# A change to a kernel

A Trainium2 kernel in Tile for eight cores. Each change is traced through the code before it is run; then its result is given, and at the end why.

## The inputs

From the reference program:

~~~python
kernel_name = 'mk_seq_postln_d1_jaxref_r8_63142f'
~~~

The reference program's inputs, by name, type and shape, before any split over the cores:

~~~text
L0_attn_x: bfloat16 [16, 512, 128]
L0_attn_Wq: bfloat16 [128, 128]
L0_attn_bq: bfloat16 [128]
L0_attn_Wk: bfloat16 [128, 128]
L0_attn_bk: bfloat16 [128]
L0_attn_Wv: bfloat16 [128, 128]
L0_attn_bv: bfloat16 [128]
L0_attn_Wo: bfloat16 [128, 128]
L0_attn_bo: bfloat16 [128]
L0_ffn_Wg: bfloat16 [128, 8]
L0_ffn_We: bfloat16 [8, 128, 128]
L0_ffn_be: bfloat16 [8, 128]
~~~

## The kernel

This version passes the check below.

~~~python
import numpy as np
import ml_dtypes
from contextlib import ExitStack
import concourse.bass as bass
from concourse import mybir
BF = mybir.dt.bfloat16
F32 = mybir.dt.float32
AF = mybir.ActivationFunctionType
OP = mybir.AluOpType
AX = mybir.AxisListType
ET = mybir.EngineType
bf16 = ml_dtypes.bfloat16
def input_shard_spec():
    return {"L0_attn_x": (("core_a", "core_b", "hbm"), None, None)}
def _consts():
    c = {}
    I = np.eye(128, dtype=np.float32)
    R = np.zeros((128, 128), np.float32)
    for h in range(16):
        for d in range(8):
            if d < 4:
                R[h * 8 + d + 4, h * 8 + d] = -1.0
            else:
                R[h * 8 + d - 4, h * 8 + d] = 1.0
    C = I - 1.0 / 128
    row0 = np.zeros((128, 128), np.float32)
    row0[0] = 1.0
    c["mats"] = np.concatenate([I, R], 1).astype(bf16)
    c["mats2"] = np.concatenate([C, np.zeros((128, 8)), np.full((128, 1), 1 / 128, np.float32), row0], 1).astype(bf16)
    theta = 1250.0 ** (-2.0 * np.arange(4) / 8)
    pos = np.arange(1, 513)
    ang = theta[:, None].astype(np.float32) * pos[None, :].astype(np.float32)
    cos = np.tile(np.cos(ang), (32, 1))
    sin = np.tile(np.sin(ang), (32, 1))
    s = 1 / np.sqrt(8.0)
    cs = np.stack([cos * s, sin * s, cos, sin], 1).astype(bf16)
    c["cs"] = np.stack([cs[:, :, :256], cs[:, :, 256:]], 0)
    km = np.zeros((128, 16), np.float32)
    for p in range(128):
        km[p, p // 8] = 1
    c["km"] = km
    return c
def kernel(tc, ins, outs):
    nc = tc.nc
    K = _consts()
    x, out = ins["L0_attn_x"], outs[0]
    d_mats = nc.inline_tensor(K["mats"], name="c_mats")
    d_mats2 = nc.inline_tensor(K["mats2"], name="c_mats2")
    d_cs = nc.inline_tensor(K["cs"], name="c_cs")
    d_km = nc.inline_tensor(K["km"], name="c_km")
    W = {k: ins["L0_attn_" + k] for k in ("Wq", "Wk", "Wv", "Wo", "bq", "bk", "bv", "bo")}
    with ExitStack() as es:
        cp = es.enter_context(tc.sbuf_pool(name="const", bufs=1))
        wk = es.enter_context(tc.sbuf_pool(name="work", bufs=2))
        sm = es.enter_context(tc.sbuf_pool(name="small", bufs=2))
        pp = es.enter_context(tc.sbuf_pool(name="ptiles", bufs=22))
        U = [(0, 0, (0, 1)), (0, 1, (0, 1)), (1, 0, (0, 1)), (1, 1, (0,)), (1, 1, (1,))]
        ps_s = es.enter_context(tc.psum_pool(name="ps_s", bufs=2))
        ps_o = es.enter_context(tc.psum_pool(name="ps_o", bufs=1))
        ps_m = es.enter_context(tc.psum_pool(name="ps_m", bufs=3))
        mats = cp.tile([128, 256], BF, name="mats")
        ident, rotm = mats[:, 0:128], mats[:, 128:256]
        M = cp.tile([128, 265], BF, name="M")
        cen, row0 = M[:, 0:128], M[:, 137:265]
        xs = [cp.tile([128, 2, 128], BF, name=f"xs{u}") for u in range(4)]
        w_sb = {k: cp.tile([128, 128], BF, name="w" + k) for k in ("Wq", "Wk", "Wv", "Wo")}
        cs = [cp.tile([128, 4, 256], BF, name=f"cs{i}") for i in range(2)]
        km = cp.tile([128, 16], F32, name="km")
        we = cp.tile([128, 8, 128], BF, name="we")
        bcol = {k: cp.tile([128, 1], BF, name="c" + k) for k in ("bq", "bk", "bv", "bo")}
        beS = cp.tile([128, 2, 128], BF, name="beS")
        def ldx(eng, u):
            eng.dma_start(out=xs[u][:], in_=x[u // 2, (u % 2) * 256:(u % 2) * 256 + 256].rearrange("(t p) d -> p t d", p=128))
        def ldb(eng, k):
            eng.dma_start(out=bcol[k][:], in_=W[k].rearrange("(p o) -> p o", o=1))
        nc.sync.dma_start(out=mats[:], in_=d_mats[:, :])
        nc.scalar.dma_start(out=w_sb["Wq"][:], in_=W["Wq"][:, :])
        ldx(nc.sync, 0)
        nc.scalar.dma_start(out=w_sb["Wk"][:], in_=W["Wk"][:, :])
        ldb(nc.sync, "bq")
        ldb(nc.scalar, "bk")
        nc.scalar.preload_act_table_set("natural_log_exp_and_others")
        nc.sync.dma_start(out=cs[0][:], in_=d_cs[0])
        nc.sync.dma_start(out=km[:], in_=d_km[:, :])
        nc.sync.dma_start(out=w_sb["Wv"][:], in_=W["Wv"][:, :])
        ldx(nc.sync, 1)
        nc.sync.dma_start(out=cs[1][:], in_=d_cs[1])
        ldx(nc.sync, 2)
        ldx(nc.sync, 3)
        nc.sync.dma_start(out=M[:], in_=d_mats2[:, :])
        nc.sync.dma_start(out=M[:, 128:136], in_=ins["L0_ffn_Wg"][:, :])
        nc.sync.dma_start(out=w_sb["Wo"][:], in_=W["Wo"][:, :])
        ldb(nc.sync, "bv")
        ldb(nc.sync, "bo")
        va = [cp.tile([128, 2, 16, 9], BF, name=f"va{u}") for u in range(4)]
        kM = [cp.tile([128, 16, 256], BF, name=f"kM{u}") for u in range(4)]
        onesm = cp.tile([128, 512], BF, name="onesm")
        nc.vector.memset(onesm[:], 1.0)
        nc.gpsimd.memset(va[0][:], 1.0)
        nc.gpsimd.memzero(kM[2][:])
        nc.gpsimd.memset(va[2][:], 1.0)
        nc.gpsimd.memset(va[1][:], 1.0)
        nc.gpsimd.memzero(kM[1][:])
        nc.gpsimd.memset(va[3][:], 1.0)
        nc.gpsimd.memzero(kM[3][:])
        nc.gpsimd.dma_start(out=we[:], in_=ins["L0_ffn_We"].rearrange("e d h -> d e h"))
        nc.gpsimd.memzero(beS[:])
        for i in range(2):
            nc.gpsimd.dma_start(out=beS[8 * i:8 * i + 8, i, :], in_=ins["L0_ffn_be"][:, :])
        epsc = cp.tile([128, 2], F32, name="epsc")
        nc.vector.memset(epsc[:, 0:1], 1e-5)
        nc.vector.memset(epsc[:, 1:2], 1e-10)
        dpad = [cp.tile([128, 128], BF, name=f"dpad{i}") for i in range(2)]
        for t in dpad:
            nc.gpsimd.memzero(t[:])
        brow = cp.tile([128, 138], BF, name="brow")
        nc.gpsimd.memzero(brow[:])
        wqT = cp.tile([128, 256], BF, name="wqT")
        wkT = cp.tile([128, 256], BF, name="wkT")
        wvT = cp.tile([128, 128], BF, name="wvT")
        woM = cp.tile([128, 138], BF, name="woM")
        brot = cp.tile([128, 2], F32, name="brot")
        bres = cp.tile([128, 1], F32, name="bres")
        csg = cp.tile([128, 8], F32, name="csg")
        xT = [cp.tile([128, 256], BF, name=f"xT{u}") for u in range(4)]
        qT = [cp.tile([128, 256], BF, name=f"qT{u}") for u in range(4)]
        oT = [cp.tile([128, 128 * len(u[2])], BF, name=f"oT{i}") for i, u in enumerate(U)]
        res = [cp.tile([128, len(u[2]), 128], BF, name=f"res{i}") for i, u in enumerate(U)]
        every = [cp.tile([128, 8, 128 * len(u[2])], BF, name=f"every{i}") for i, u in enumerate(U)]
        def mt(shape, dt=F32, nm="m"):
            return ps_m.tile(shape, dt, name=nm, tag="m")
        def wprep(k, dst, n, act):
            p = mt([128, 512])
            nc.tensor.matmul(p[:, :n], w_sb[k][:], mats[:, :n], start=True, stop=True)
            if act:
                nc.scalar.copy(dst[:], p[:, :n])
            else:
                nc.vector.tensor_copy(out=dst[:], in_=p[:, :n])
        def prep_late():
            p = mt([128, 512])
            nc.tensor.matmul(p[:, :137], w_sb["Wo"][:], M[:, :137], start=True, stop=True)
            nc.tensor.matmul(p[:, 256:264], onesm[:, :128], M[:, 128:136], start=True, stop=True)
            nc.vector.tensor_copy(out=woM[:, :137], in_=p[:, :137])
            nc.vector.tensor_copy(out=csg[:], in_=p[:, 256:264])
            yield
            yield
            p = mt([128, 512])
            nc.tensor.matmul(p[:1, :137], bcol["bo"][:], M[:, :137], start=True, stop=False)
            nc.tensor.matmul(p[:1, :137], bcol["bv"][:], woM[:, :137], start=False, stop=True)
            nc.vector.tensor_copy(out=brow[:1, :137], in_=p[:1, :137])
            p = mt([128, 512])
            nc.tensor.matmul(p[:, :1], cen, bcol["bo"][:], start=True, stop=False)
            nc.tensor.matmul(p[:, :1], woM[:, 0:128], bcol["bv"][:], start=False, stop=True)
            nc.vector.tensor_copy(out=bres[:], in_=p[:, :1])
            yield
        def xpose(w, act=False):
            p = mt([128, 2, 128], BF, "mt")
            for i in range(2):
                nc.tensor.transpose(p[:, i], xs[w][:, i], ident)
            nc.vector.tensor_copy(out=xT[w][:], in_=p[:].rearrange("a b c -> a (b c)"))
        def rope_mm(w, src):
            p = mt([128, 2, 256])
            for r in range(2):
                nc.tensor.matmul(p[:, r], src[:, r * 128:(r + 1) * 128], xT[w][:], start=True, stop=True)
            return p
        def rope_dve(w, p, dst, bk, bi, ci):
            t = wk.tile([128, 2, 256], BF, name="ropet")
            for r in range(2):
                bias = bcol[bk][:] if r == 0 else brot[:, bi:bi + 1]
                nc.vector.scalar_tensor_tensor(t[:, r], p[:, r], bias, cs[w % 2][:, ci + r], op0=OP.add, op1=OP.mult)
            nc.vector.tensor_add(dst, t[:, 0], t[:, 1])
        def vproj(w):
            p = mt([128, 2, 128])
            for kb in range(2):
                nc.tensor.matmul(p[:, kb], xT[w][:, kb * 128:(kb + 1) * 128], wvT[:], start=True, stop=True)
            nc.vector.tensor_copy(out=va[w][:, :, :, 0:8], in_=p[:].rearrange("p k (h d) -> p k h d", d=8))
        def proj_q(w):
            xpose(w)
            yield
            rope_dve(w, rope_mm(w, wqT), qT[w][:], "bq", 0, 0)
            yield
        def proj_k(w):
            kk = wk.tile([128, 256], BF, name="kk")
            rope_dve(w, rope_mm(w, wkT), kk[:], "bk", 1, 2)
            for h in range(16):
                nc.sync.dma_start(out=kM[w][8 * h:8 * h + 8, h], in_=kk[8 * h:8 * h + 8, :])
            yield
            vproj(w)
            yield
        def ffn(u, tail=False):
            b, H, qts = U[u]
            nt = len(qts)
            w = b * 2 + H
            o0 = qts[0] * 128
            xTu, oTu = xT[w][:, o0:o0 + 128 * nt], oT[u][:]
            p = mt([128, 512])
            nc.tensor.matmul(p[:, :128 * nt], cen, xTu, start=True, stop=False)
            nc.tensor.matmul(p[:, :128 * nt], woM[:, 0:128], oTu, start=False, stop=True)
            rcT = wk.tile([128, 256], BF, name="rcT")
            nc.vector.tensor_scalar(rcT[:, :128 * nt], p[:, :128 * nt], bres[:], None, op0=OP.add)
            rcv = rcT[:, :128 * nt].rearrange("d (p i) -> d i p", i=nt)
            xv = xTu.rearrange("d (p i) -> d i p", i=nt)
            ov = oTu.rearrange("d (p i) -> d i p", i=nt)
            yield
            r = mt([128, nt, 256])
            for i in range(nt):
                nc.tensor.matmul(r[:, i, :137], row0, brow[:, :137], start=True, stop=False)
                nc.tensor.matmul(r[:, i, :137], xv[:, i], M[:, :137], start=False, stop=False)
                nc.tensor.matmul(r[:, i, :137], ov[:, i], woM[:, :137], start=False, stop=True)
            B = [128, nt, 8]
            lg = sm.tile([128, 2, 8], F32, name="lg")[:, :nt]
            mean = sm.tile([128, 2], F32, name="mean")[:, :nt]
            st = sm.tile([128, 2, 6], F32, name="st")[:, :nt]
            mv = sm.tile([128, 2, 2], F32, name="mv")[:, :nt]
            for i in range(nt):
                nc.vector.bn_stats(st[:, i], r[:, i, 0:128])
            nc.vector.tensor_copy(out=mean, in_=r[:, :, 136])
            for i in range(nt):
                nc.vector.bn_aggr(mv[:, i], st[:, i])
            nc.vector.tensor_tensor(lg, csg[:].unsqueeze(1).to_broadcast(B), mean.unsqueeze(2).to_broadcast(B), op=OP.mult)
            nc.vector.tensor_tensor(lg, r[:, :, 128:136], lg, op=OP.subtract)
            yield
            lnv = sm.tile([128, 2], F32, name="lnv")[:, :nt]
            rstd = sm.tile([128, 2], F32, name="rstd")[:, :nt]
            std = sm.tile([128, 2], F32, name="std")[:, :nt]
            nc.scalar.activation(lnv, mv[:, :, 1], AF.Ln, bias=epsc[:, 0:1])
            nc.scalar.activation(rstd, lnv, AF.Exp, scale=-0.5)
            nc.scalar.activation(std, lnv, AF.Exp, scale=0.5)
            top = sm.tile([128, 2, 8], F32, name="top")[:, :nt]
            for i in range(nt):
                nc.vector.max(top[:, i], lg[:, i])
            e = sm.tile([128, 2, 8], F32, name="e")[:, :nt]
            for i in range(nt):
                nc.vector.tensor_scalar(e[:, i], lg[:, i], top[:, i, 0:1], rstd[:, i:i + 1], op0=OP.subtract, op1=OP.mult)
            yield
            ee = sm.tile([128, 2, 8], F32, name="ee")[:, :nt]
            nc.scalar.activation(ee, e, AF.Exp)
            em = sm.tile([128, 2, 8], F32, name="em")[:, :nt]
            den = sm.tile([128, 2], F32, name="den")[:, :nt]
            for i in range(nt):
                nc.vector.scalar_tensor_tensor(em[:, i], lg[:, i], top[:, i, 1:2], ee[:, i], op0=OP.is_ge, op1=OP.mult)
            nc.vector.reduce_sum(den, em, axis=AX.X)
            rden = sm.tile([128, 2], F32, name="rden")[:, :nt]
            nc.vector.reciprocal(rden, den)
            disp = sm.tile([128, 2, 8], F32, name="disp")[:, :nt]
            nc.vector.tensor_tensor(disp, em, rden.unsqueeze(2).to_broadcast(B), op=OP.mult)
            dp = dpad[u % 2]
            nc.vector.tensor_tensor(dp[:, 0:8 * nt].rearrange("p (a b) -> p a b", b=8), disp, std.unsqueeze(2).to_broadcast(B), op=OP.mult)
            yield
            prod = wk.tile([128, 2, 8, 128], BF, name="prod")
            for i in range(nt):
                for eh in range(2):
                    p = mt([128, 4, 128])
                    nc.tensor.matmul(p[:], rcv[:, i], we[:, eh * 4:eh * 4 + 4], start=True, stop=True)
                    if tail and eh == 1:
                        for k in range(4):
                            nc.scalar.activation(prod[:, i, eh * 4 + k], p[:, k], AF.Copy, scale=disp[:, i, eh * 4 + k:eh * 4 + k + 1])
                    else:
                        nc.vector.tensor_tensor(prod[:, i, eh * 4:eh * 4 + 4], p[:],
                                                disp[:, i, eh * 4:eh * 4 + 4].unsqueeze(2).to_broadcast([128, 4, 128]), op=OP.mult)
                    if eh == 0 and i == nt - 1:
                        p = mt([128, 128], BF, "mt")
                        nc.tensor.transpose(p[:], dp[:], ident)
                        dT = sm.tile([128, 128], BF, name="dT")
                        nc.vector.tensor_copy(out=dT[:], in_=p[:])
                    yield
            acc = mt([128, nt, 128])
            for i in range(nt):
                nc.tensor.matmul(acc[:, i], rcv[:, i], ident, start=True, stop=False)
                nc.tensor.matmul(acc[:, i], dT[:], beS[:, i], start=False, stop=False)
                for ex in range(8):
                    nc.tensor.matmul(acc[:, i], ident, prod[:, i, ex], start=False, stop=(ex == 7))
                if i < nt - 1:
                    yield
            st2 = sm.tile([128, 2, 6], F32, name="st2")[:, :nt]
            mv2 = sm.tile([128, 2, 2], F32, name="mv2")[:, :nt]
            for i in range(nt):
                nc.vector.bn_stats(st2[:, i], acc[:, i])
            for i in range(nt):
                nc.vector.bn_aggr(mv2[:, i], st2[:, i])
            vv = sm.tile([128, 2], F32, name="vv")[:, :nt]
            nc.vector.scalar_tensor_tensor(vv, mv[:, :, 1], 1e-5, mv2[:, :, 1], op0=OP.mult, op1=OP.add)
            yield
            nc.scalar.activation(vv, vv, AF.Ln, bias=epsc[:, 1:2])
            rstd2 = sm.tile([128, 2], F32, name="rstd2")[:, :nt]
            nc.scalar.activation(rstd2, vv, AF.Exp, scale=-0.5)
            for i in range(nt):
                nc.vector.tensor_scalar(res[u][:, i], acc[:, i], mv2[:, i, 0:1], rstd2[:, i:i + 1], op0=OP.subtract, op1=OP.mult)
            with tc.collective(replica_groups=[list(range(8))], shared_outs=[every[u][:]], sems=1) as cc:
                (recv,) = cc.sems
                inc = cc.remote_dma_broadcast_einops(every[u][:], res[u][:].rearrange("p i d -> p (i d)"), remote_sem=recv, repeat="R p f -> S p R f")
                cc.wait_inc(recv, inc, acquire=[every[u][:]])
            if nt == 2:
                ovw = out.rearrange("(r c) (h p i) d -> c h p r (i d)", c=2, h=2, i=2)[b, H]
            else:
                ovw = out.rearrange("(r c) (t p) d -> c t p r d", c=2, p=128)[b, 2 * H + qts[0]]
            nc.sync.dma_start(out=ovw, in_=every[u][:])
            yield
        def mk(u, heads, kb):
            b, H, qts = U[u]
            qs = [q for q in qts if 2 * H + q >= kb]
            w = 128 * len(qs)
            n = 1024 // w
            return [(u, [(h, kb, i * w, w) for i, h in enumerate(heads[g:g + n])]) for g in range(0, len(heads), n)]
        lo, hi = list(range(8)), list(range(8, 16))
        S = []
        for hd in (lo, hi):
            S += mk(0, hd, 0) + mk(0, hd, 1)
        S += mk(1, lo, 0) + mk(1, lo, 1)
        for hd in (lo, hi):
            S += mk(2, hd, 0) + mk(2, hd, 1)
        S += mk(1, lo, 3) + mk(1, lo, 2)
        S += mk(1, hi, 0) + mk(1, hi, 1) + mk(1, hi, 3) + mk(1, hi, 2)
        for hd in (lo, hi):
            S += mk(3, hd, 2) + mk(3, hd, 0) + mk(3, hd, 1)
        for hd in (lo, hi):
            S += mk(4, hd, 3) + mk(4, hd, 0) + mk(4, hd, 1) + mk(4, hd, 2)
        pts = {}
        blk = {}
        po_t = {}
        done_g = set()
        cnt_u = {u: 16 * len(U[u][2]) for u in range(len(U))}
        def emit_scores(n):
            u, s = S[n]
            b, H, qts = U[u]
            sc = ps_s.tile([128, 1024], F32, name="sc")
            q1 = (qts[-1] + 1) * 128
            for h, kb, c0, w in s:
                nc.tensor.matmul(sc[:, c0:c0 + w], kM[b * 2 + kb // 2][:, h, (kb % 2) * 128:(kb % 2) * 128 + 128],
                                 qT[b * 2 + H][:, q1 - w:q1], start=True, stop=True)
            return sc
        def emit_exp(n, sc):
            u, s = S[n]
            b, H, qts = U[u]
            pt = pp.tile([128, 1024], BF, name="pt")
            nc.scalar.activation(pt[:], sc[:], AF.Exp)
            pts[n] = pt
            kb, w = s[0][1], s[0][3]
            q0 = qts[-1] + 1 - w // 128
            for h, _, c0, _ in s:
                for j in range(w // 128):
                    blk[(u, q0 + j, h, kb)] = (n, c0 + 128 * j)
            if 2 * H + q0 == kb:
                v = pt[:].rearrange("p (c x) -> p c x", x=w)[:, :, 0:128]
                nc.gpsimd.affine_select(out=v, in_=v, pattern=[[0, 1024 // w], [1, 128]], compare_op=OP.is_ge,
                                        fill=0.0, base=0, channel_multiplier=-1)
            out_g = []
            for h, _, _, _ in s:
                for q in qts:
                    if (u, q, h) not in done_g and all((u, q, h, k) in blk for k in range(2 * H + q + 1)):
                        done_g.add((u, q, h))
                        out_g.append((u, q, h))
            return out_g
        def emit_pv(g):
            u, q, h = g
            b, H, qts = U[u]
            if u not in po_t:
                po_t[u] = ps_o.tile([128, len(qts), 16, 9], F32, name="po")
            po = po_t[u]
            kbs = sorted(range(2 * H + q + 1), key=lambda k: blk[(u, q, h, k)][0])
            for j, kb in enumerate(kbs):
                n, c0 = blk[(u, q, h, kb)]
                nc.tensor.matmul(po[:, q - qts[0], h, :], pts[n][:, c0:c0 + 128], va[b * 2 + kb // 2][:, kb % 2, h, :],
                                 start=(j == 0), stop=(j == len(kbs) - 1))
            cnt_u[u] -= 1
            if cnt_u[u] == 0:
                f = finish_unit(u)
                next(f)
                bg.append(f)
                bg.append(ffn(u, tail=(u == len(U) - 1)))
            return len(kbs)
        def finish_unit(u):
            nt = len(U[u][2])
            po = po_t[u]
            rs = sm.tile([128, 2, 16], F32, name="rs")[:, :nt]
            nc.vector.reciprocal(rs, po[:, :, :, 8])
            on = wk.tile([128, 2, 16, 8], BF, name="on")[:, :nt]
            nc.vector.tensor_tensor(on, po[:, :, :, 0:8], rs.unsqueeze(3).to_broadcast([128, nt, 16, 8]), op=OP.mult)
            yield
            p = mt([128, 2, 128], BF, "mt")
            for i in range(nt):
                nc.tensor.transpose(p[:, i], on[:, i].rearrange("p h d -> p (h d)"), ident)
            nc.vector.tensor_copy(out=oT[u][:], in_=p[:, :nt].rearrange("a b c -> a (b c)"))
            yield
        from collections import deque
        bg = deque()
        def pump(k):
            while k > 0 and bg:
                try:
                    next(bg[0])
                    k -= 1
                except StopIteration:
                    bg.popleft()
        with tc.manual_schedule(engines={ET.PE, ET.Activation, ET.DVE}):
            p = mt([128, 512])
            for _ in range(5):
                nc.tensor.matmul(p[:], onesm[:, :128], onesm[:], start=True, stop=True)
            wprep("Wq", wqT, 256, True)
            xpose(0)
            wprep("Wk", wkT, 256, True)
            p = mt([128, 512])
            nc.tensor.matmul(p[:, 0:1], rotm, bcol["bq"][:], start=True, stop=True)
            nc.tensor.matmul(p[:, 1:2], rotm, bcol["bk"][:], start=True, stop=True)
            nc.vector.tensor_copy(out=brot[:], in_=p[:, :2])
            pq = rope_mm(0, wqT)
            pk = rope_mm(0, wkT)
            tq = wk.tile([128, 2, 256], BF, name="tq")
            for r in range(2):
                bias = bcol["bq"][:] if r == 0 else brot[:, 0:1]
                nc.scalar.activation(tq[:, r], pq[:, r], AF.Identity, bias=bias)
            kk0 = wk.tile([128, 256], BF, name="kk")
            rope_dve(0, pk, kk0[:], "bk", 1, 2)
            nc.vector.tensor_tensor(tq[:], tq[:], cs[0][:, 0:2], op=OP.mult)
            nc.vector.tensor_add(qT[0][:], tq[:, 0], tq[:, 1])
            def mask0(h, act=False):
                if act:
                    nc.scalar.activation(kM[0][:, h], kk0[:], AF.Copy, scale=km[:, h:h + 1])
                else:
                    nc.vector.tensor_scalar(kM[0][:, h], kk0[:], km[:, h:h + 1], None, op0=OP.mult)
            mask0(0)
            mask0(2, True)
            mask0(1)
            mask0(3, True)
            sc = emit_scores(0)
            for h in (4, 5, 6, 7):
                mask0(h)
            wprep("Wv", wvT, 128, False)
            sc1 = emit_scores(1)
            vproj(0)
            for h in range(8, 16):
                mask0(h)
            gens = {("q", w): proj_q(w) for w in (1, 2, 3)}
            gens.update({("k", w): proj_k(w) for w in (1, 2, 3)})
            for key in (("q", 1), ("q", 2), ("k", 2), ("k", 1)):
                bg.append(gens[key])
            bg.append(prep_late())
            bg.append(gens[("q", 3)])
            bg.append(gens[("k", 3)])
            def require(n):
                u, s = S[n]
                b, H, qts = U[u]
                need = {("q", b * 2 + H)} | {("k", b * 2 + e[1] // 2) for e in s}
                for key in need:
                    while key in gens and gens[key] in bg:
                        pump(1)
            N = len(S)
            pvq = deque()
            scs = {0: sc, 1: sc1}
            for n in range(N):
                new = emit_exp(n, scs.pop(n))
                if n + 1 < N and n + 1 not in scs:
                    require(n + 1)
                    scs[n + 1] = emit_scores(n + 1)
                cnt = 0
                while pvq and pvq[0][0] <= n - 1 and cnt < 12:
                    cnt += emit_pv(pvq.popleft()[1])
                for g in new:
                    pvq.append((n, g))
                pump(1)
            while pvq:
                emit_pv(pvq.popleft()[1])
            pump(10000)
~~~

## The check

Each version is built for the chip and then run in the instruction-level simulator with its race detector on. The run must end, and the outputs must be finite and agree with the reference within bounds. A version can fail by a data race, a semaphore race, a deadlock, NaN or inf, wrong values, a read of memory that it has not written, or a refusal by the build. The simulator fills memory that was never written with NaN and refuses most reads of bytes that still belong to an earlier tile. Tile gives a tile its slot at its first write; tiles of one tag take their slots in the order in which the code first writes them, while other ready work may be reordered; a deadlock over slots is found when the kernel is built. The race detector takes semaphore waits and drains, with what follows from them, as order. Queue order serves between TensorE's matmuls and transposes, except in the row-tile case below; on another engine it does not order a compute instruction's write after an earlier compute instruction's read, whatever the distance. It also counts as data races, when nothing orders them, two engines on one PSUM bank and 32-partition quadrant, reads included; two matmuls from different row tiles of one tiling mode into one bank and quadrant; and two Pool instructions in which different Q7 cores both read or both write the same 16 partitions, the cores being counted from each operand's start partition. A wait on an engine's compute instruction covers its earlier compute instructions. Most reads of SBUF or PSUM bytes last written under another tensor's name are refused, padding included.

## Change 1, to the kernel above

~~~diff
--- before.py
+++ after.py
@@ -1,5 +1,6 @@
 import numpy as np
 import ml_dtypes
+from collections import deque
 from contextlib import ExitStack
 import concourse.bass as bass
 from concourse import mybir
@@ -35,9 +36,9 @@
     s = 1 / np.sqrt(8.0)
     cs = np.stack([cos * s, sin * s, cos, sin], 1).astype(bf16)
     c["cs"] = np.stack([cs[:, :, :256], cs[:, :, 256:]], 0)
-    km = np.zeros((128, 16), np.float32)
+    km = np.zeros((128, 4), np.float32)
     for p in range(128):
-        km[p, p // 8] = 1
+        km[p, (p // 8) % 4] = 1
     c["km"] = km
     return c
 def kernel(tc, ins, outs):
@@ -51,13 +52,14 @@
     W = {k: ins["L0_attn_" + k] for k in ("Wq", "Wk", "Wv", "Wo", "bq", "bk", "bv", "bo")}
     with ExitStack() as es:
         cp = es.enter_context(tc.sbuf_pool(name="const", bufs=1))
-        wk = es.enter_context(tc.sbuf_pool(name="work", bufs=2))
-        sm = es.enter_context(tc.sbuf_pool(name="small", bufs=2))
-        pp = es.enter_context(tc.sbuf_pool(name="ptiles", bufs=22))
+        wk = es.enter_context(tc.sbuf_pool(name="work", bufs=4))
+        sm = es.enter_context(tc.sbuf_pool(name="small", bufs=5))
+        pp = es.enter_context(tc.sbuf_pool(name="ptiles", bufs=14))
+        M_BUFS = 3
         U = [(0, 0, (0, 1)), (0, 1, (0, 1)), (1, 0, (0, 1)), (1, 1, (0,)), (1, 1, (1,))]
         ps_s = es.enter_context(tc.psum_pool(name="ps_s", bufs=2))
         ps_o = es.enter_context(tc.psum_pool(name="ps_o", bufs=1))
-        ps_m = es.enter_context(tc.psum_pool(name="ps_m", bufs=3))
+        ps_m = es.enter_context(tc.psum_pool(name="ps_m", bufs=M_BUFS))
         mats = cp.tile([128, 256], BF, name="mats")
         ident, rotm = mats[:, 0:128], mats[:, 128:256]
         M = cp.tile([128, 265], BF, name="M")
@@ -65,7 +67,7 @@
         xs = [cp.tile([128, 2, 128], BF, name=f"xs{u}") for u in range(4)]
         w_sb = {k: cp.tile([128, 128], BF, name="w" + k) for k in ("Wq", "Wk", "Wv", "Wo")}
         cs = [cp.tile([128, 4, 256], BF, name=f"cs{i}") for i in range(2)]
-        km = cp.tile([128, 16], F32, name="km")
+        km = cp.tile([128, 4], F32, name="km")
         we = cp.tile([128, 8, 128], BF, name="we")
         bcol = {k: cp.tile([128, 1], BF, name="c" + k) for k in ("bq", "bk", "bv", "bo")}
         beS = cp.tile([128, 2, 128], BF, name="beS")
@@ -93,16 +95,13 @@
         ldb(nc.sync, "bv")
         ldb(nc.sync, "bo")
         va = [cp.tile([128, 2, 16, 9], BF, name=f"va{u}") for u in range(4)]
-        kM = [cp.tile([128, 16, 256], BF, name=f"kM{u}") for u in range(4)]
+        kM = [cp.tile([128, 4, 256], BF, name=f"kM{u}") for u in range(4)]
         onesm = cp.tile([128, 512], BF, name="onesm")
         nc.vector.memset(onesm[:], 1.0)
         nc.gpsimd.memset(va[0][:], 1.0)
-        nc.gpsimd.memzero(kM[2][:])
         nc.gpsimd.memset(va[2][:], 1.0)
         nc.gpsimd.memset(va[1][:], 1.0)
-        nc.gpsimd.memzero(kM[1][:])
         nc.gpsimd.memset(va[3][:], 1.0)
-        nc.gpsimd.memzero(kM[3][:])
         nc.gpsimd.dma_start(out=we[:], in_=ins["L0_ffn_We"].rearrange("e d h -> d e h"))
         nc.gpsimd.memzero(beS[:])
         for i in range(2):
@@ -110,7 +109,7 @@
         epsc = cp.tile([128, 2], F32, name="epsc")
         nc.vector.memset(epsc[:, 0:1], 1e-5)
         nc.vector.memset(epsc[:, 1:2], 1e-10)
-        dpad = [cp.tile([128, 128], BF, name=f"dpad{i}") for i in range(2)]
+        dpad = [cp.tile([128, 128], BF, name=f"dpad{i}") for i in range(5)]
         for t in dpad:
             nc.gpsimd.memzero(t[:])
         brow = cp.tile([128, 138], BF, name="brow")
@@ -127,87 +126,133 @@
         oT = [cp.tile([128, 128 * len(u[2])], BF, name=f"oT{i}") for i, u in enumerate(U)]
         res = [cp.tile([128, len(u[2]), 128], BF, name=f"res{i}") for i, u in enumerate(U)]
         every = [cp.tile([128, 8, 128 * len(u[2])], BF, name=f"every{i}") for i, u in enumerate(U)]
+        m_live = []
+        def m_free():
+            return len(m_live) < M_BUFS or not m_live[len(m_live) - M_BUFS]
         def mt(shape, dt=F32, nm="m"):
-            return ps_m.tile(shape, dt, name=nm, tag="m")
+            assert m_free()
+            m_live.append(True)
+            return len(m_live) - 1, ps_m.tile(shape, dt, name=nm, tag="m")
+        def mfree(ix):
+            m_live[ix] = False
+        def slots(k=1):
+            while any(len(m_live) + i >= M_BUFS and m_live[len(m_live) + i - M_BUFS] for i in range(k)):
+                yield
         def wprep(k, dst, n, act):
-            p = mt([128, 512])
+            ix, p = mt([128, 512])
             nc.tensor.matmul(p[:, :n], w_sb[k][:], mats[:, :n], start=True, stop=True)
             if act:
                 nc.scalar.copy(dst[:], p[:, :n])
             else:
                 nc.vector.tensor_copy(out=dst[:], in_=p[:, :n])
+            mfree(ix)
         def prep_late():
-            p = mt([128, 512])
+            yield from slots()
+            ix, p = mt([128, 512])
             nc.tensor.matmul(p[:, :137], w_sb["Wo"][:], M[:, :137], start=True, stop=True)
             nc.tensor.matmul(p[:, 256:264], onesm[:, :128], M[:, 128:136], start=True, stop=True)
+            yield
             nc.vector.tensor_copy(out=woM[:, :137], in_=p[:, :137])
             nc.vector.tensor_copy(out=csg[:], in_=p[:, 256:264])
-            yield
-            yield
-            p = mt([128, 512])
+            mfree(ix)
+            yield
+            yield from slots()
+            ix, p = mt([128, 512])
             nc.tensor.matmul(p[:1, :137], bcol["bo"][:], M[:, :137], start=True, stop=False)
             nc.tensor.matmul(p[:1, :137], bcol["bv"][:], woM[:, :137], start=False, stop=True)
+            nc.tensor.matmul(p[:, 256:257], cen, bcol["bo"][:], start=True, stop=False)
+            nc.tensor.matmul(p[:, 256:257], woM[:, 0:128], bcol["bv"][:], start=False, stop=True)
+            yield
             nc.vector.tensor_copy(out=brow[:1, :137], in_=p[:1, :137])
-            p = mt([128, 512])
-            nc.tensor.matmul(p[:, :1], cen, bcol["bo"][:], start=True, stop=False)
-            nc.tensor.matmul(p[:, :1], woM[:, 0:128], bcol["bv"][:], start=False, stop=True)
-            nc.vector.tensor_copy(out=bres[:], in_=p[:, :1])
-            yield
-        def xpose(w, act=False):
-            p = mt([128, 2, 128], BF, "mt")
+            nc.vector.tensor_copy(out=bres[:], in_=p[:, 256:257])
+            mfree(ix)
+        def xpose_pe(w):
+            ix, p = mt([128, 2, 128], BF, "mt")
             for i in range(2):
                 nc.tensor.transpose(p[:, i], xs[w][:, i], ident)
+            return ix, p
+        def xpose_dve(w, ixp):
+            ix, p = ixp
             nc.vector.tensor_copy(out=xT[w][:], in_=p[:].rearrange("a b c -> a (b c)"))
+            mfree(ix)
         def rope_mm(w, src):
-            p = mt([128, 2, 256])
+            ix, p = mt([128, 2, 256])
             for r in range(2):
                 nc.tensor.matmul(p[:, r], src[:, r * 128:(r + 1) * 128], xT[w][:], start=True, stop=True)
-            return p
-        def rope_dve(w, p, dst, bk, bi, ci):
+            return ix, p
+        def rope_dve(w, ixp, dst, bk, bi, ci):
+            ix, p = ixp
             t = wk.tile([128, 2, 256], BF, name="ropet")
             for r in range(2):
                 bias = bcol[bk][:] if r == 0 else brot[:, bi:bi + 1]
                 nc.vector.scalar_tensor_tensor(t[:, r], p[:, r], bias, cs[w % 2][:, ci + r], op0=OP.add, op1=OP.mult)
             nc.vector.tensor_add(dst, t[:, 0], t[:, 1])
-        def vproj(w):
-            p = mt([128, 2, 128])
+            mfree(ix)
+        def masks(w, kk):
+            for j in range(4):
+                nc.vector.tensor_scalar(kM[w][:, j], kk[:], km[:, j:j + 1], None, op0=OP.mult)
+        def v_pe(w):
+            ix, p = mt([128, 2, 128])
             for kb in range(2):
                 nc.tensor.matmul(p[:, kb], xT[w][:, kb * 128:(kb + 1) * 128], wvT[:], start=True, stop=True)
+            return ix, p
+        def v_dve(w, ixp):
+            ix, p = ixp
             nc.vector.tensor_copy(out=va[w][:, :, :, 0:8], in_=p[:].rearrange("p k (h d) -> p k h d", d=8))
-        def proj_q(w):
-            xpose(w)
-            yield
-            rope_dve(w, rope_mm(w, wqT), qT[w][:], "bq", 0, 0)
-            yield
-        def proj_k(w):
+            mfree(ix)
+        def proj(w):
+            yield from slots()
+            a = xpose_pe(w)
+            yield
+            xpose_dve(w, a)
+            yield
+            yield from slots(2)
+            pq = rope_mm(w, wqT)
+            pk = rope_mm(w, wkT)
+            yield
+            rope_dve(w, pq, qT[w][:], "bq", 0, 0)
             kk = wk.tile([128, 256], BF, name="kk")
-            rope_dve(w, rope_mm(w, wkT), kk[:], "bk", 1, 2)
-            for h in range(16):
-                nc.sync.dma_start(out=kM[w][8 * h:8 * h + 8, h], in_=kk[8 * h:8 * h + 8, :])
-            yield
-            vproj(w)
-            yield
-        def ffn(u, tail=False):
+            rope_dve(w, pk, kk[:], "bk", 1, 2)
+            yield
+            yield from slots()
+            a = v_pe(w)
+            masks(w, kk)
+            yield
+            v_dve(w, a)
+        def post(u, tail=False):
             b, H, qts = U[u]
             nt = len(qts)
             w = b * 2 + H
             o0 = qts[0] * 128
+            B = [128, nt, 8]
+            po = po_t[u]
+            rs = sm.tile([128, 2, 16], F32, name="rs")[:, :nt]
+            nc.vector.reciprocal(rs, po[:, :, :, 8])
+            on = wk.tile([128, 2, 16, 8], BF, name="on")[:, :nt]
+            nc.vector.tensor_tensor(on, po[:, :, :, 0:8], rs.unsqueeze(3).to_broadcast([128, nt, 16, 8]), op=OP.mult)
+            po_free.append(u)
+            yield
+            yield from slots()
+            ix, p = mt([128, 2, 128], BF, "mt")
+            for i in range(nt):
+                nc.tensor.transpose(p[:, i], on[:, i].rearrange("p h d -> p (h d)"), ident)
+            yield
+            nc.vector.tensor_copy(out=oT[u][:], in_=p[:, :nt].rearrange("a b c -> a (b c)"))
+            mfree(ix)
+            yield
             xTu, oTu = xT[w][:, o0:o0 + 128 * nt], oT[u][:]
-            p = mt([128, 512])
-            nc.tensor.matmul(p[:, :128 * nt], cen, xTu, start=True, stop=False)
-            nc.tensor.matmul(p[:, :128 * nt], woM[:, 0:128], oTu, start=False, stop=True)
-            rcT = wk.tile([128, 256], BF, name="rcT")
-            nc.vector.tensor_scalar(rcT[:, :128 * nt], p[:, :128 * nt], bres[:], None, op0=OP.add)
-            rcv = rcT[:, :128 * nt].rearrange("d (p i) -> d i p", i=nt)
             xv = xTu.rearrange("d (p i) -> d i p", i=nt)
             ov = oTu.rearrange("d (p i) -> d i p", i=nt)
-            yield
-            r = mt([128, nt, 256])
+            yield from slots(2)
+            ir, r = mt([128, nt, 256])
             for i in range(nt):
                 nc.tensor.matmul(r[:, i, :137], row0, brow[:, :137], start=True, stop=False)
                 nc.tensor.matmul(r[:, i, :137], xv[:, i], M[:, :137], start=False, stop=False)
                 nc.tensor.matmul(r[:, i, :137], ov[:, i], woM[:, :137], start=False, stop=True)
-            B = [128, nt, 8]
+            ix, p = mt([128, 512])
+            nc.tensor.matmul(p[:, :128 * nt], cen, xTu, start=True, stop=False)
+            nc.tensor.matmul(p[:, :128 * nt], woM[:, 0:128], oTu, start=False, stop=True)
+            yield
             lg = sm.tile([128, 2, 8], F32, name="lg")[:, :nt]
             mean = sm.tile([128, 2], F32, name="mean")[:, :nt]
             st = sm.tile([128, 2, 6], F32, name="st")[:, :nt]
@@ -219,6 +264,15 @@
                 nc.vector.bn_aggr(mv[:, i], st[:, i])
             nc.vector.tensor_tensor(lg, csg[:].unsqueeze(1).to_broadcast(B), mean.unsqueeze(2).to_broadcast(B), op=OP.mult)
             nc.vector.tensor_tensor(lg, r[:, :, 128:136], lg, op=OP.subtract)
+            mfree(ir)
+            top = sm.tile([128, 2, 8], F32, name="top")[:, :nt]
+            rcT = wk.tile([128, 256], BF, name="rcT")
+            nc.vector.tensor_scalar(rcT[:, :128 * nt], p[:, :128 * nt], bres[:], None, op0=OP.add)
+            mfree(ix)
+            for i in range(nt):
+                nc.vector.max(top[:, i], lg[:, i])
+            rcv = rcT[:, :128 * nt].rearrange("d (p i) -> d i p", i=nt)
+            yield
             yield
             lnv = sm.tile([128, 2], F32, name="lnv")[:, :nt]
             rstd = sm.tile([128, 2], F32, name="rstd")[:, :nt]
@@ -226,15 +280,14 @@
             nc.scalar.activation(lnv, mv[:, :, 1], AF.Ln, bias=epsc[:, 0:1])
             nc.scalar.activation(rstd, lnv, AF.Exp, scale=-0.5)
             nc.scalar.activation(std, lnv, AF.Exp, scale=0.5)
-            top = sm.tile([128, 2, 8], F32, name="top")[:, :nt]
-            for i in range(nt):
-                nc.vector.max(top[:, i], lg[:, i])
+            yield
             e = sm.tile([128, 2, 8], F32, name="e")[:, :nt]
             for i in range(nt):
                 nc.vector.tensor_scalar(e[:, i], lg[:, i], top[:, i, 0:1], rstd[:, i:i + 1], op0=OP.subtract, op1=OP.mult)
             yield
             ee = sm.tile([128, 2, 8], F32, name="ee")[:, :nt]
             nc.scalar.activation(ee, e, AF.Exp)
+            yield
             em = sm.tile([128, 2, 8], F32, name="em")[:, :nt]
             den = sm.tile([128, 2], F32, name="den")[:, :nt]
             for i in range(nt):
@@ -244,27 +297,41 @@
             nc.vector.reciprocal(rden, den)
             disp = sm.tile([128, 2, 8], F32, name="disp")[:, :nt]
             nc.vector.tensor_tensor(disp, em, rden.unsqueeze(2).to_broadcast(B), op=OP.mult)
-            dp = dpad[u % 2]
+            dp = dpad[u]
             nc.vector.tensor_tensor(dp[:, 0:8 * nt].rearrange("p (a b) -> p a b", b=8), disp, std.unsqueeze(2).to_broadcast(B), op=OP.mult)
-            yield
             prod = wk.tile([128, 2, 8, 128], BF, name="prod")
+            dT = sm.tile([128, 128], BF, name="dT")
+            pend = []
+            def dve_prod():
+                ix, p, i, eh = pend.pop(0)
+                if eh < 0:
+                    nc.vector.tensor_copy(out=dT[:], in_=p[:])
+                elif tail and eh == 1:
+                    for k in range(4):
+                        nc.scalar.activation(prod[:, i, eh * 4 + k], p[:, k], AF.Copy, scale=disp[:, i, eh * 4 + k:eh * 4 + k + 1])
+                else:
+                    nc.vector.tensor_tensor(prod[:, i, eh * 4:eh * 4 + 4], p[:],
+                                            disp[:, i, eh * 4:eh * 4 + 4].unsqueeze(2).to_broadcast([128, 4, 128]), op=OP.mult)
+                mfree(ix)
             for i in range(nt):
                 for eh in range(2):
-                    p = mt([128, 4, 128])
+                    if pend:
+                        dve_prod()
+                    yield from slots()
+                    ix, p = mt([128, 4, 128])
                     nc.tensor.matmul(p[:], rcv[:, i], we[:, eh * 4:eh * 4 + 4], start=True, stop=True)
-                    if tail and eh == 1:
-                        for k in range(4):
-                            nc.scalar.activation(prod[:, i, eh * 4 + k], p[:, k], AF.Copy, scale=disp[:, i, eh * 4 + k:eh * 4 + k + 1])
-                    else:
-                        nc.vector.tensor_tensor(prod[:, i, eh * 4:eh * 4 + 4], p[:],
-                                                disp[:, i, eh * 4:eh * 4 + 4].unsqueeze(2).to_broadcast([128, 4, 128]), op=OP.mult)
-                    if eh == 0 and i == nt - 1:
-                        p = mt([128, 128], BF, "mt")
-                        nc.tensor.transpose(p[:], dp[:], ident)
-                        dT = sm.tile([128, 128], BF, name="dT")
-                        nc.vector.tensor_copy(out=dT[:], in_=p[:])
+                    pend.append((ix, p, i, eh))
                     yield
-            acc = mt([128, nt, 128])
+            dve_prod()
+            yield from slots()
+            ix, p = mt([128, 128], BF, "mt")
+            nc.tensor.transpose(p[:], dp[:], ident)
+            pend.append((ix, p, 0, -1))
+            yield
+            dve_prod()
+            yield
+            yield from slots()
+            ix, acc = mt([128, nt, 128])
             for i in range(nt):
                 nc.tensor.matmul(acc[:, i], rcv[:, i], ident, start=True, stop=False)
                 nc.tensor.matmul(acc[:, i], dT[:], beS[:, i], start=False, stop=False)
@@ -272,6 +339,7 @@
                     nc.tensor.matmul(acc[:, i], ident, prod[:, i, ex], start=False, stop=(ex == 7))
                 if i < nt - 1:
                     yield
+            yield
             st2 = sm.tile([128, 2, 6], F32, name="st2")[:, :nt]
             mv2 = sm.tile([128, 2, 2], F32, name="mv2")[:, :nt]
             for i in range(nt):
@@ -281,11 +349,14 @@
             vv = sm.tile([128, 2], F32, name="vv")[:, :nt]
             nc.vector.scalar_tensor_tensor(vv, mv[:, :, 1], 1e-5, mv2[:, :, 1], op0=OP.mult, op1=OP.add)
             yield
+            yield
             nc.scalar.activation(vv, vv, AF.Ln, bias=epsc[:, 1:2])
             rstd2 = sm.tile([128, 2], F32, name="rstd2")[:, :nt]
             nc.scalar.activation(rstd2, vv, AF.Exp, scale=-0.5)
+            yield
             for i in range(nt):
                 nc.vector.tensor_scalar(res[u][:, i], acc[:, i], mv2[:, i, 0:1], rstd2[:, i:i + 1], op0=OP.subtract, op1=OP.mult)
+            mfree(ix)
             with tc.collective(replica_groups=[list(range(8))], shared_outs=[every[u][:]], sems=1) as cc:
                 (recv,) = cc.sems
                 inc = cc.remote_dma_broadcast_einops(every[u][:], res[u][:].rearrange("p i d -> p (i d)"), remote_sem=recv, repeat="R p f -> S p R f")
@@ -295,26 +366,19 @@
             else:
                 ovw = out.rearrange("(r c) (t p) d -> c t p r d", c=2, p=128)[b, 2 * H + qts[0]]
             nc.sync.dma_start(out=ovw, in_=every[u][:])
-            yield
-        def mk(u, heads, kb):
+        def mk(u, gs, kb):
             b, H, qts = U[u]
             qs = [q for q in qts if 2 * H + q >= kb]
             w = 128 * len(qs)
-            n = 1024 // w
-            return [(u, [(h, kb, i * w, w) for i, h in enumerate(heads[g:g + n])]) for g in range(0, len(heads), n)]
-        lo, hi = list(range(8)), list(range(8, 16))
+            n = 512 // w
+            return [(u, [(4 * g + j0 + j, kb, 512 * gi + j * w, w) for j in range(n) for gi, g in enumerate(gs)])
+                    for j0 in range(0, 4, n)]
+        lo, hi = (0, 1), (2, 3)
         S = []
-        for hd in (lo, hi):
-            S += mk(0, hd, 0) + mk(0, hd, 1)
-        S += mk(1, lo, 0) + mk(1, lo, 1)
-        for hd in (lo, hi):
-            S += mk(2, hd, 0) + mk(2, hd, 1)
-        S += mk(1, lo, 3) + mk(1, lo, 2)
-        S += mk(1, hi, 0) + mk(1, hi, 1) + mk(1, hi, 3) + mk(1, hi, 2)
-        for hd in (lo, hi):
-            S += mk(3, hd, 2) + mk(3, hd, 0) + mk(3, hd, 1)
-        for hd in (lo, hi):
-            S += mk(4, hd, 3) + mk(4, hd, 0) + mk(4, hd, 1) + mk(4, hd, 2)
+        for u, kbs in ((0, (0, 1)), (2, (0, 1)), (1, (2, 3, 0, 1)), (3, (2, 0, 1)), (4, (3, 0, 1, 2))):
+            for gs in (lo, hi):
+                for kb in kbs:
+                    S += mk(u, gs, kb)
         pts = {}
         blk = {}
         po_t = {}
@@ -326,8 +390,9 @@
             sc = ps_s.tile([128, 1024], F32, name="sc")
             q1 = (qts[-1] + 1) * 128
             for h, kb, c0, w in s:
-                nc.tensor.matmul(sc[:, c0:c0 + w], kM[b * 2 + kb // 2][:, h, (kb % 2) * 128:(kb % 2) * 128 + 128],
-                                 qT[b * 2 + H][:, q1 - w:q1], start=True, stop=True)
+                g = slice(32 * (h // 4), 32 * (h // 4) + 32)
+                nc.tensor.matmul(sc[:, c0:c0 + w], kM[b * 2 + kb // 2][g, h % 4, (kb % 2) * 128:(kb % 2) * 128 + 128],
+                                 qT[b * 2 + H][g, q1 - w:q1], start=True, stop=True)
             return sc
         def emit_exp(n, sc):
             u, s = S[n]
@@ -364,99 +429,84 @@
                                  start=(j == 0), stop=(j == len(kbs) - 1))
             cnt_u[u] -= 1
             if cnt_u[u] == 0:
-                f = finish_unit(u)
-                next(f)
-                bg.append(f)
-                bg.append(ffn(u, tail=(u == len(U) - 1)))
+                gens.append(post(u, tail=(u == len(U) - 1)))
             return len(kbs)
-        def finish_unit(u):
-            nt = len(U[u][2])
-            po = po_t[u]
-            rs = sm.tile([128, 2, 16], F32, name="rs")[:, :nt]
-            nc.vector.reciprocal(rs, po[:, :, :, 8])
-            on = wk.tile([128, 2, 16, 8], BF, name="on")[:, :nt]
-            nc.vector.tensor_tensor(on, po[:, :, :, 0:8], rs.unsqueeze(3).to_broadcast([128, nt, 16, 8]), op=OP.mult)
-            yield
-            p = mt([128, 2, 128], BF, "mt")
-            for i in range(nt):
-                nc.tensor.transpose(p[:, i], on[:, i].rearrange("p h d -> p (h d)"), ident)
-            nc.vector.tensor_copy(out=oT[u][:], in_=p[:, :nt].rearrange("a b c -> a (b c)"))
-            yield
-        from collections import deque
-        bg = deque()
-        def pump(k):
-            while k > 0 and bg:
+        po_free = []
+        gens = []
+        def advance():
+            for g in list(gens):
                 try:
-                    next(bg[0])
-                    k -= 1
+                    next(g)
                 except StopIteration:
-                    bg.popleft()
+                    gens.remove(g)
         with tc.manual_schedule(engines={ET.PE, ET.Activation, ET.DVE}):
-            p = mt([128, 512])
+            ix, p = mt([128, 512])
             for _ in range(5):
                 nc.tensor.matmul(p[:], onesm[:, :128], onesm[:], start=True, stop=True)
+            mfree(ix)
             wprep("Wq", wqT, 256, True)
-            xpose(0)
+            a = xpose_pe(0)
+            xpose_dve(0, a)
             wprep("Wk", wkT, 256, True)
-            p = mt([128, 512])
+            ix, p = mt([128, 512])
             nc.tensor.matmul(p[:, 0:1], rotm, bcol["bq"][:], start=True, stop=True)
             nc.tensor.matmul(p[:, 1:2], rotm, bcol["bk"][:], start=True, stop=True)
             nc.vector.tensor_copy(out=brot[:], in_=p[:, :2])
-            pq = rope_mm(0, wqT)
+            mfree(ix)
+            iq, pq = rope_mm(0, wqT)
             pk = rope_mm(0, wkT)
             tq = wk.tile([128, 2, 256], BF, name="tq")
             for r in range(2):
                 bias = bcol["bq"][:] if r == 0 else brot[:, 0:1]
                 nc.scalar.activation(tq[:, r], pq[:, r], AF.Identity, bias=bias)
+            mfree(iq)
             kk0 = wk.tile([128, 256], BF, name="kk")
             rope_dve(0, pk, kk0[:], "bk", 1, 2)
             nc.vector.tensor_tensor(tq[:], tq[:], cs[0][:, 0:2], op=OP.mult)
             nc.vector.tensor_add(qT[0][:], tq[:, 0], tq[:, 1])
-            def mask0(h, act=False):
-                if act:
-                    nc.scalar.activation(kM[0][:, h], kk0[:], AF.Copy, scale=km[:, h:h + 1])
-                else:
-                    nc.vector.tensor_scalar(kM[0][:, h], kk0[:], km[:, h:h + 1], None, op0=OP.mult)
-            mask0(0)
-            mask0(2, True)
-            mask0(1)
-            mask0(3, True)
-            sc = emit_scores(0)
-            for h in (4, 5, 6, 7):
-                mask0(h)
+            nc.vector.tensor_scalar(kM[0][:, 0], kk0[:], km[:, 0:1], None, op0=OP.mult)
+            scs = {0: emit_scores(0)}
+            for j in (1, 2, 3):
+                nc.vector.tensor_scalar(kM[0][:, j], kk0[:], km[:, j:j + 1], None, op0=OP.mult)
             wprep("Wv", wvT, 128, False)
-            sc1 = emit_scores(1)
-            vproj(0)
-            for h in range(8, 16):
-                mask0(h)
-            gens = {("q", w): proj_q(w) for w in (1, 2, 3)}
-            gens.update({("k", w): proj_k(w) for w in (1, 2, 3)})
-            for key in (("q", 1), ("q", 2), ("k", 2), ("k", 1)):
-                bg.append(gens[key])
-            bg.append(prep_late())
-            bg.append(gens[("q", 3)])
-            bg.append(gens[("k", 3)])
+            scs[1] = emit_scores(1)
+            v_dve(0, v_pe(0))
+            pg = {w: proj(w) for w in (2, 1, 3)}
+            gens.append(pg[2])
+            starts = {3: pg[1], 6: pg[3], 9: prep_late()}
             def require(n):
                 u, s = S[n]
                 b, H, qts = U[u]
-                need = {("q", b * 2 + H)} | {("k", b * 2 + e[1] // 2) for e in s}
-                for key in need:
-                    while key in gens and gens[key] in bg:
-                        pump(1)
+                for w in {b * 2 + H} | {b * 2 + e[1] // 2 for e in s}:
+                    while w in pg and (pg[w] in gens or pg[w] in starts.values()):
+                        if pg[w] not in gens:
+                            gens.append(pg[w])
+                            for k in [k for k, v in starts.items() if v is pg[w]]:
+                                del starts[k]
+                        advance()
             N = len(S)
             pvq = deque()
-            scs = {0: sc, 1: sc1}
+            last_u = None
             for n in range(N):
                 new = emit_exp(n, scs.pop(n))
                 if n + 1 < N and n + 1 not in scs:
                     require(n + 1)
                     scs[n + 1] = emit_scores(n + 1)
+                advance()
+                if n in starts:
+                    gens.append(starts.pop(n))
                 cnt = 0
-                while pvq and pvq[0][0] <= n - 1 and cnt < 12:
+                while pvq and pvq[0][0] <= n - 1 and cnt < 14:
+                    u = pvq[0][1][0]
+                    if u not in po_t and po_t and len(po_free) < len(po_t):
+                        break
                     cnt += emit_pv(pvq.popleft()[1])
                 for g in new:
                     pvq.append((n, g))
-                pump(1)
-            while pvq:
-                emit_pv(pvq.popleft()[1])
-            pump(10000)
+            while pvq or gens:
+                while pvq:
+                    u = pvq[0][1][0]
+                    if u not in po_t and po_t and len(po_free) < len(po_t):
+                        break
+                    emit_pv(pvq.popleft()[1])
+                advance()
~~~

### Trace

1. Diff, hunk by hunk.
   - `km` becomes [128,4], column `(p // 8) % 4`.
   - Pools: wk 2→4, sm 2→5, ptiles 22→14; ps_m stays 3 through `M_BUFS`.
   - `kM` becomes [128,4,256]; its memzeros and the masking DMAs go. `dpad` becomes 5 tiles.
   - `mt` returns an index and asserts a free slot; `mfree` and `slots` do the bookkeeping.
   - `prep_late` is split by yields; `bres` now comes from column 256 of a shared bank.
   - Projections become `proj`; finish and ffn become `post`.
   - `mk` and `S` are regrouped; score matmuls contract over 32 partitions.
   - `bg`/`pump` are replaced by `gens`/`advance`, where every generator takes one step. `starts = {3: pg[1], 6: pg[3], 9: prep_late()}`.

2. Row tiles. Could two row tiles write one bank? `512 * gi + j * w` puts the first group of `gs` in columns 0–511 and the second in 512–1023. `sc` is 4 KiB per partition, two banks. With w=256, S[0] is heads 0, 4, 1, 5 at c0 = 0, 512, 256, 768: groups 0 and 1 keep separate banks. With w=128 there are four heads per bank. S[3] takes groups 2 and 3; its slot was last used by S[1], and the `AF.Exp` read of S[1] stands between, waiting on the PE and waited on by it. No conflict.

3. Is the 32-row contraction right? Group g = h//4 starts at 0/32/64/96 for both operands. `km` column h%4 keeps rows 8(h%4)..+7 inside the group, which are head h's. All four columns of `kM` are written, by `masks` or at startup, so the removed memzeros are not needed.

4. Causal mask. For u=1, kb=3: w=128, q0=1, and 2+1=3 is the diagonal; for kb=2: w=256, q0=0, also diagonal. u=3 has kb 2, u=4 has kb 3. `affine_select` takes the first 128 columns of each w chunk, as needed.

5. PSUM count: ps_s 4 banks, ps_o 1, ps_m 3, making 8. In the shared bank of `prep_late`, the second group's `start=True` comes after the first group ended. The Trainium skill's PSUM page says `first_mm` clears bits, not data, so columns 0–136 survive.

6. `mt` indices at startup: warmup 0, Wq 1, xpose 2, Wk 3, brot 4, pq 5, pk 6, Wv 7, v_pe 8. Each is marked free before index+3 is taken. The loop starts with nine entries, none live.

7. With generators now interleaved, does `post(0)` run after `prep_late` has written `woM`, `csg`, `brow` and `bres`? First, when unit 0 ends. It owns S[0..5] (kb0 twice and kb1 once per `gs`) and `cnt_u[0]` = 32. P·V work: n=1 four groups, n=2 four; n=3 sees eight groups of 2 matmuls and stops at 14, seven done; n=4 one plus four; n=5 four; n=6 seven; n=7 the last one. So `gens.append(post(...))` happens at n=7, after that trip's `advance()`.

8. Now the steps by trip.
   - n=0..2: pg[2] takes index 9, frees it, takes 10 and 11. n=3: frees them; pg[1] joins.
   - n=4: pg[2] takes 12, pg[1] takes 13. n=5: `require(6)` advances once: pg[2] ends (12 free), 13 free; the main advance gives pg[1] 14 and 15.
   - n=6: both free; pg[3] joins. n=7: pg[1] takes 16, pg[3] takes 17; `post(0)` joins.
   - n=8: pg[1] ends, 17 free, `post(0)` does `rs`/`on`.
   - n=9: pg[3] takes 18, 19; `post(0)` takes 20 (17 is free) and transposes. Then `prep_late` joins, after `post(0)` in the list.
   - n=10: pg[3] frees 18, 19; `post(0)` copies `oT` and frees 20; `prep_late` takes 21.

9. n=11: `require(12)` needs w=1, already done, so there is one advance. pg[3] takes 22. `post(0)` reaches `yield from slots(2)` with length 23: it tests 20 (free) and 21 (live), and stalls. `prep_late` then copies `woM` and `csg` and frees 21. That stall saves `woM` and `csg`: they are written before any use.

10. n=12: pg[3] frees 22 and ends. `post(0)` tests 20 and 21, both free, takes 23 and 24, and issues `nc.tensor.matmul(r[:, i, :137], row0, brow[:, :137], ...)`. `brow` holds only its Pool memzero; the copy into `brow[:1, :137]` has not been issued. The bias row is thus missing for unit 0. Only afterwards in this trip does `prep_late` take 25 and issue its second group of matmuls.

11. n=13: list order is `post(0)`, then `prep_late`. `post(0)` issues `nc.vector.tensor_scalar(rcT[:, :128 * nt], p[:, :128 * nt], bres[:], None, op0=OP.add)`. The only write of `bres` is `nc.vector.tensor_copy(out=bres[:], in_=p[:, 256:257])`, in `prep_late`'s next step, later in this same advance. `bres` has no memset or DMA. Could scheduling swap the two? Both are DVE instructions inside `tc.manual_schedule` with DVE listed, and dependencies are tracked in traced order, which makes the later write wait for the read instead. The read therefore meets bytes never written under that name.

12. Could an unseen advance bring `prep_late` forward? `require` pulls only `pg` entries out of `starts`; `prep_late` enters only at n=9, and every extra advance steps both generators alike. Nothing closes this.

13. Remaining places. sm tags are used once per unit, five uses for five buffers. The wk tags `on`, `rcT`, `prod` make their fifth use in unit 4, near n=40, long after unit 0's. Unit 2 waits for `po` until `po_free` has unit 0, appended after the `on` multiply. No slot cycle was found.

14. Weighing: the stale `brow` at n=12 would give finite wrong values for nonzero biases. The `bres` read at n=13 is a use of never-written SBUF on every schedule and stops the run or brings NaN before any output is compared. The build might object to a tile read before its first write, but the plain forecast is a read of unwritten memory.

Verdict before the run: it reads memory that it has not written, or goes out of bounds (chance of passing: 4 in 100).

### Result

The version read memory that it had not written, or went out of bounds.

~~~text
concourse.bass_interp.WorkerFailure: Worker process crashed during simulation: 1 (exit code 1), 2 (exit code 1), 3 (exit code 1), 4 (exit code 1), 5 (exit code 1), 6 (exit code 1), 7 (exit code 1), 8 (exit code 1)
Worker 1 raised RuntimeError: Attempt to read data for sbuf tensor kM0_157 (id: 29) accessed memory that's uninitialized
(The other workers' errors are in this exception's `raised`, and on stderr.)
~~~

## Trying a fix

The message names kM0, of which `emit_scores(0)` reads columns too early. The new `mk` gives S[0], with w=256 and n=2, heads 0, 4, 1, 5, so `h % 4` is 0 and 1. Before it only `kM[0][:, 0]` is written; column 1 follows in `for j in (1, 2, 3)`. The regrouped `mk` with the one-column startup set this off. Column 1 must be written first; S[1] takes heads 2, 6, 3, 7, after all four columns. Moving the mask keeps the grouping. The same slip stands in steps 10 to 13: `post(0)` reads `brow` and `bres` before the last step of `prep_late` writes them. A repair can hold `post` until that generator ends, at a place where it owns no slot; a changed start trip alone would rest on a count.

~~~diff
--- before.py
+++ after.py
@@ -128,4 +128,5 @@
         every = [cp.tile([128, 8, 128 * len(u[2])], BF, name=f"every{i}") for i, u in enumerate(U)]
         m_live = []
+        late = []
         def m_free():
             return len(m_live) < M_BUFS or not m_live[len(m_live) - M_BUFS]
@@ -167,4 +168,5 @@
             nc.vector.tensor_copy(out=bres[:], in_=p[:, 256:257])
             mfree(ix)
+            late.append(True)
         def xpose_pe(w):
             ix, p = mt([128, 2, 128], BF, "mt")
@@ -244,4 +246,6 @@
             xv = xTu.rearrange("d (p i) -> d i p", i=nt)
             ov = oTu.rearrange("d (p i) -> d i p", i=nt)
+            while not late:
+                yield
             yield from slots(2)
             ir, r = mt([128, nt, 256])
@@ -465,7 +469,8 @@
             nc.vector.tensor_tensor(tq[:], tq[:], cs[0][:, 0:2], op=OP.mult)
             nc.vector.tensor_add(qT[0][:], tq[:, 0], tq[:, 1])
-            nc.vector.tensor_scalar(kM[0][:, 0], kk0[:], km[:, 0:1], None, op0=OP.mult)
+            for j in (0, 1):
+                nc.vector.tensor_scalar(kM[0][:, j], kk0[:], km[:, j:j + 1], None, op0=OP.mult)
             scs = {0: emit_scores(0)}
-            for j in (1, 2, 3):
+            for j in (2, 3):
                 nc.vector.tensor_scalar(kM[0][:, j], kk0[:], km[:, j:j + 1], None, op0=OP.mult)
             wprep("Wv", wvT, 128, False)
~~~

Both columns that S[0] reads are now written before it, and `brow` and `bres` before any `post` reads them. Waiting holds no `ps_m` slot and `prep_late` joins at n=9, so it ends at n=13 and `post(0)` goes on at n=14. The shift of the `post` generators stays far from the fifth use of a `wk` tag. What remains is a fault hidden behind the first read, such as a slot deadlock over 14 `pt` buffers or a race in row-tiled scores. Chance of passing: 82 in 100.

The patched version passed the check.

The run confirms that the failing read is gone and that nothing behind it fails; the patched version was not run on a chip. The patch cures both faults, since the masks and the `late` gate supply the missing writes before their readers. No run tested the gate alone. With the gate, `post(0)` issues its `r` matmuls at n=14 instead of n=12. Starting `prep_late` earlier in `starts` would be another place to mend.

## Why change 1 failed

The rule that decides both faults, on `kM0` and on `bres`, is the check's own: a matmul or a DVE instruction may not read SBUF that was never written, and a write traced after the read does not help. Before the change, `mask0` ran for heads 0 to 3 ahead of `emit_scores(0)`, and the first-in, first-out `bg` finished `prep_late` before any `ffn`. On a chip, by the code, heads 1 and 5 would take scores from whatever SBUF held (not run).

The trace in hindsight. The outcome was reached by a wrong cause: the trace blamed `bres`, while the run stopped earlier, on `kM0`.

Step 3 fails by not asking when: "All four columns of `kM` are written, by `masks` or at startup" holds over the whole kernel, but does not show that each column is written before its first read. Step 2 had already listed heads 0, 4, 1, 5, which need column 1.

Step 14 is false in making the `bres` read at n=13 the one that "stops the run": the matmuls of `emit_scores(0)` come before the loop in traced order.

Steps 7 to 13 recount correctly on `bres` and `brow`, so theirs is a second fault by the code, though no run reached it. The patched version lacks it: `prep_late` still ends at n=13, but `post(0)` waits for `late` and goes on at n=14.

To carry over. When a change regroups reads, removes an initial fill, or moves a write or its generator, list what each affected reader reads, from the first score group on, and check that each part was written earlier in traced order, not merely somewhere in the kernel.
